# A change to a kernel

A Trainium2 kernel in Tile for eight cores. Each change is traced through the code before it is run; then its result is given, and at the end why.

## The inputs

From the reference program:

~~~python
kernel_name = 'mk_seq_postln_d1_jaxref_r8_9f4dc8'
~~~

The reference program's inputs, by name, type and shape, before any split over the cores:

~~~text
L0_attn_x: bfloat16 [8, 512, 128]
L0_attn_Wq: bfloat16 [128, 128]
L0_attn_Wk: bfloat16 [128, 128]
L0_attn_Wv: bfloat16 [128, 128]
L0_attn_Wb: bfloat16 [128, 4]
L0_attn_conv_q: bfloat16 [128, 1, 4]
L0_attn_conv_k: bfloat16 [128, 1, 4]
L0_attn_conv_v: bfloat16 [128, 1, 4]
L0_attn_g: bfloat16 [32]
L0_attn_Wo: bfloat16 [128, 128]
L0_ffn_gate_w: bfloat16 [64, 128]
L0_ffn_gate_bias: bfloat16 [64]
L0_ffn_Wg: bfloat16 [64, 88, 128]
L0_ffn_Wu: bfloat16 [64, 88, 128]
L0_ffn_Wd: bfloat16 [64, 128, 88]
L0_ffn_Sg: bfloat16 [176, 128]
L0_ffn_Su: bfloat16 [176, 128]
L0_ffn_Sd: bfloat16 [128, 176]
~~~

## The kernel

This version passes the check below. Parts that the changes do not touch are left out, as marked.

~~~python
import numpy as np
from concourse import mybir
import concourse.bass as bass
F = mybir.dt.float32
B = mybir.dt.bfloat16
R = mybir.dt.float32r
I32 = mybir.dt.int32
AF = mybir.ActivationFunctionType
OP = mybir.AluOpType
AX = mybir.AxisListType
class Lazy:
    def __init__(self, buf, chain, ap):
        self.buf, self.chain, self.ap_ = buf, chain, ap
    def _next(self, name, a, k):
        return Lazy(self.buf, self.chain + [(name, a, k)], getattr(self.ap_, name)(*a, **k))
    def __getitem__(self, idx):
        return self._next("__getitem__", (idx,), {})
    def rearrange(self, *a, **k):
        return self._next("rearrange", a, k)
    def bitcast(self, *a):
        return self._next("bitcast", a, {})
    def unsqueeze(self, *a):
        return self._next("unsqueeze", a, {})
    def to_broadcast(self, *a):
        return self._next("to_broadcast", a, {})
    @property
    def shape(self):
        return self.ap_.shape
    @property
    def dtype(self):
        return self.ap_.dtype
    def resolve(self):
        ap = self.buf.cls.phys[self.buf.slot]
        for name, a, k in self.chain:
            ap = getattr(ap, name)(*a, **k)
        return ap
class Buf:
    def __init__(self, cls, group):
        self.cls, self.group, self.slot, self.left = cls, group, None, 0
    def __getitem__(self, idx):
        return Lazy(self, [("__getitem__", (idx,), {})], self.cls.phys[0][idx])
class BufClass:
    def __init__(self, phys, psum, limits=None):
        self.phys, self.psum, self.limits = phys, psum, limits or {}
        self.free = [(0.0, i) for i in range(len(phys))]
        self.used = {}
    def new(self, group="a"):
        return Buf(self, group)
class Op:
    __slots__ = ("alts", "prio", "deps", "bufs", "eng", "end", "start", "idx", "extra", "done", "cls")
def _is_ap(x):
    return isinstance(x, (bass.AP, Lazy))
def _res(x):
    return x.resolve() if isinstance(x, Lazy) else x
def _size(dt):
    return 2 if dt == B else 4
def _n(ap):
    n = 1
    for d in ap.shape[1:]:
        n *= d
    return n
class Sched:
    LAT = {
# ... lines 64 to 69 left out
    def __init__(self, real):
        self.real = real
        self.ops = []
        self.hist = {}
        self.off = 0
        self.cls = 2
        self.avail = {}
    def engine(self, name):
        return Eng(self, (name,))
    def any(self, *names):
        return Eng(self, names)
    def _key(self, ap):
        if isinstance(ap, Lazy):
            return id(ap.buf), [(0, 1 << 30)]
        sz = _size(ap.dtype)
        ps = ap.ap[0][0]
        los = [ap.offset % ps if ps > 1 else 0]
        dims = sorted(([st, n] for st, n in ap.ap[1:] if n > 1 and st), reverse=True)
        while dims and len(los) * dims[0][1] <= 16 and len(dims) > 1:
            st, n = dims.pop(0)
            los = [lo + st * i for lo in los for i in range(n)]
        w = 1 + sum(st * (n - 1) for st, n in dims)
        return ap.tensor.name, [(lo * sz, (lo + w) * sz) for lo in los]
    def add(self, alts, reads, writes, extra=0.0):
        op = Op()
        op.alts, op.prio, op.extra, op.done = alts, len(self.ops) + self.off, extra, False
        op.idx = len(self.ops)
        op.deps = set()
        op.bufs = []
        op.start = 0.0
        op.cls = self.cls
        new = []
        for w, aps in ((False, reads), (True, writes)):
            for ap in aps:
                k, iv = self._key(ap)
                if isinstance(ap, Lazy) and ap.buf not in op.bufs:
                    op.bufs.append(ap.buf)
                    ap.buf.left += 1
                if k in self.avail:
                    op.start = max(op.start, self.avail[k])
                for j, iv2, w2 in self.hist.get(k, ()):
                    if (w or w2) and j not in op.deps and any(l < h2 and l2 < h for l, h in iv for l2, h2 in iv2):
                        op.deps.add(j)
                new.append((k, iv, w))
        for k, iv, w in new:
            self.hist.setdefault(k, []).append((op.idx, iv, w))
        self.ops.append(op)
        return op
    def run(self, filler, t0):
# ... lines 119 to 126 left out
        free = {}
# ... lines 128 to 142 left out
        while avail:
            cand = []
            for i in avail:
# ... lines 146 to 153 left out
                if opts:
                    f, e, r, dur = min(opts)
                    cand.append((max(r, free.get(e, 0.0)), r, o, e, dur))
            assert cand, "buffers are exhausted"
            best = None
            urgent = [(c[1], c[3]) for c in cand if c[2].cls == 0]
            for st, r, o, e, dur in cand:
                if o.cls and any(e == e2 and r2 < st + dur - 0.04 for r2, e2 in urgent):
                    continue
                if best is None or st < best[0] - 0.03:
                    best = (st, r, o, e, dur)
                elif st <= best[0] + 0.03 and o.prio < best[2].prio:
                    best = (st, r, o, e, dur)
            st, r, o, e, dur = best
            if e == "PE" and filler and "PE" in free and st - free["PE"] > 0.25:
# ... lines 169 to 190 left out
        for st, o, e in order:
# ... lines 192 to 197 left out
    def __init__(self, sch, names):
        self.sch, self.names = sch, names
# ... lines 200 to 208 left out
                def fn(nme=nme):
                    m = meth
                    if nme == "ACT" and m == "tensor_copy":
                        m = "copy"
                    f = getattr(self.sch.real[nme], m)
                    return f(*[_res(x) for x in a], **{kk: _res(v) for kk, v in k.items()})
# ... lines 215 to 217 left out
def _psum(x):
    if isinstance(x, Lazy):
        return x.buf.cls.psum
    return x.space == bass.MemoryType.PSUM
def cost(e, meth, out, reads, k):
# ... lines 223 to 233 left out
    if e == "ACT":
        ext = 0.13 if any(_is_ap(v) for kk, v in k.items() if kk in ("scale", "bias")) else 0
        return (51 if ps else 93) / 1000.0 + n / 1200.0 + ext
    if meth == "tensor_copy":
        return 0.1 + n * 1.8 / 1000
    if k.get("op") == OP.pow:
        return 0.66
    return (0.15 if n <= 8 else 0.11) + n * 2.0 / 1000
def input_shard_spec():
    return {
        "L0_attn_x": (("core_a", "core_b", "hbm"), None, None),
        "L0_ffn_Wg": (("core_a", "core_b"), None, None),
        "L0_ffn_Wu": (("core_a", "core_b"), None, None),
        "L0_ffn_Wd": (("core_a", "core_b"), None, None),
    }
def _consts():
    p = np.arange(128)
    i, j = p[:, None], p[None, :]
    ident = (i == j).astype(np.float32)
    m8 = -((i // 8 == j // 8) & (j < i)).astype(np.float32)
    off = -((i // 64 == j // 64) & (i // 8 != j // 8) & (j < i)).astype(np.float32)
    ind = (i // 64 == np.arange(2)[None, :]).astype(np.float32)
    cf = np.concatenate([ident, m8, m8.T, off.T, ind, -ind], 1).astype(np.float32)
    am = ((p % 64)[None, :] <= np.arange(8)[:, None]).astype(np.float32).reshape(8, 128, 1)
    e = np.arange(64)[:, None]
    sel = np.concatenate([(e == 16 * m + p[None, :] // 8) for m in range(4)], 1)
    return cf, am, sel
def kernel(tc, ins, outs):
    nc = tc.nc
    import ml_dtypes
    D = {k.replace("L0_attn_", "").replace("L0_ffn_", ""): v[tuple(slice(None) for _ in v.shape)] for k, v in ins.items()}
    out = outs[0]
    cf_np, am_np, sel_np = _consts()
    cf_d = nc.inline_tensor(cf_np, name="cf_d")
    am_d = nc.inline_tensor(am_np, name="am_d")
    sel_d = nc.inline_tensor(sel_np.astype(ml_dtypes.bfloat16), name="sel_d")
    sch = Sched({"PE": nc.tensor, "DVE": nc.vector, "ACT": nc.scalar, "POOL": nc.gpsimd})
    V, S, P, T = (sch.engine(e) for e in ("DVE", "ACT", "POOL", "PE"))
    VS, VP = sch.any("DVE", "ACT"), sch.any("DVE", "POOL")
    PS = bass.MemoryType.PSUM
    with (
        tc.tile_pool(name="s", bufs=1) as sp,
        tc.tile_pool(name="p", bufs=1, space=PS) as pp,
    ):
        banks = BufClass([pp.tile([128, 512], F, name="bank%d" % i) for i in range(7)], True, {"m": 4})
        Yd = pp.tile([128, 512], F, name="Yd")
        half = BufClass([sp.tile([128, 512], B, name="half%d" % i) for i in range(20)], False)
        tmps = BufClass([sp.tile([128, 512], F, name="tmp%d" % i) for i in range(2)], False)
        def bank(group="a"):
            return banks.new(group)
        def rsqrt(x, n, name, iters=2):
            y = sp.tile([128, n], F, name=name + "y")
            t = sp.tile([128, n], F, name=name + "t")
            V.tensor_scalar(y[:].bitcast(I32), x.bitcast(I32), -0.5, 1597463007.0, op0=OP.mult, op1=OP.add)
            for _ in range(iters):
                V.scalar_tensor_tensor(t[:], y[:], -0.5, y[:], op0=OP.mult, op1=OP.mult)
                V.tensor_tensor(t[:], t[:], x, op=OP.mult)
                V.scalar_tensor_tensor(y[:], t[:], 1.5, y[:], op0=OP.add, op1=OP.mult)
            return y
        x_sb = sp.tile([128, 4, 128], B, name="x_sb")
        nc.sync.dma_start(out=x_sb[:], in_=D["x"][0].rearrange("(i p) h -> p i h", p=128))
        wqkv = sp.tile([128, 3, 128], B, name="wqkv")
        cw = sp.tile([128, 3, 512], B, name="cw")
        for i, (n, c) in enumerate([("Wq", "conv_q"), ("Wk", "conv_k"), ("Wv", "conv_v")]):
            (nc.gpsimd if i == 2 else nc.scalar).dma_start(out=wqkv[:, i], in_=D[n])
            (nc.gpsimd if i == 2 else nc.sync).dma_start(out=cw[:, i], in_=D[c].flatten().partition_broadcast(128))
        wb = sp.tile([128, 4], B, name="wb")
        nc.scalar.dma_start(out=wb[:], in_=D["Wb"])
        cf = sp.tile([128, 516], F, name="cf")
        nc.sync.dma_start(out=cf[:], in_=cf_d[:, :])
        pid = nc.sync.partition_id()
        par = (pid & 1) * 5
        wgu = sp.tile([128, 2, 6, 128], B, name="wgu")
        for g, n in enumerate(["Wg", "Wu"]):
            nc.sync.dma_start(out=wgu[:, g], in_=D[n].rearrange("e (l k) h -> (e l) k h", k=11)[:, bass.ds(par, 6)])
        wd = sp.tile([128, 1408], B, name="wd")
        nc.sync.dma_start(out=wd[:].rearrange("h (e i) -> h e i", e=16), in_=D["Wd"].rearrange("e h i -> h e i"))
        am = sp.tile([128, 1], F, name="am")
        nc.sync.dma_start(out=am[:], in_=am_d[bass.ds(pid, 1), :, :].rearrange("a p o -> p (a o)"))
        wo = sp.tile([128, 128], B, name="wo")
        nc.sync.dma_start(out=wo[:], in_=D["Wo"])
        gB = sp.tile([128, 1], B, name="gB")
        for hh in range(4):
            nc.sync.dma_start(out=gB[32 * hh:32 * hh + 32], in_=D["g"].unsqueeze(1))
        gw = sp.tile([64, 128], B, name="gw")
        nc.sync.dma_start(out=gw[:], in_=D["gate_w"])
        bias = sp.tile([128, 64], B, name="bias")
        nc.sync.dma_start(out=bias[:], in_=D["gate_bias"].partition_broadcast(128))
        sgu = sp.tile([88, 2, 2, 128], B, name="sgu")
        nc.sync.dma_start(out=sgu[:, 0], in_=D["Sg"].rearrange("(a p) h -> p a h", a=2))
        nc.sync.dma_start(out=sgu[:, 1], in_=D["Su"].rearrange("(a p) h -> p a h", a=2))
        sd = sp.tile([128, 176], B, name="sd")
        nc.sync.dma_start(out=sd[:], in_=D["Sd"])
        sel = sp.tile([64, 512], B, name="sel")
        nc.sync.dma_start(out=sel[:], in_=sel_d[:, :])
        idb = sp.tile([128, 128], B, name="idb")
        V.memset(idb[:], 0.0)
        warm = sp.tile([128, 512], B, name="warm")
        V.memset(warm[:], 0.0)
        tl = sp.tile([128, 1], F, name="tl")
        S.activation(tl[:], warm[:, 0:1], AF.Silu)
        P.affine_select(out=idb[:], in_=idb[:], pattern=[[-1, 128]], compare_op=OP.not_equal, fill=1.0, base=0, channel_multiplier=1)
        mhalf = sp.tile([128, 2], F, name="mhalf")
        V.memset(mhalf[:], -0.5)
        idr = sp.tile([128, 128], R, name="idr")
        V.tensor_copy(idr[:], idb[:])
        idr3 = sp.tile([128, 128], R, name="idr3")
        P.tensor_scalar(idr3[:], idb[:], 3.0, None, op0=OP.mult)
        idrm2 = sp.tile([128, 128], R, name="idrm2")
        P.tensor_scalar(idrm2[:], idb[:], -2.0, None, op0=OP.mult)
        filler = lambda: nc.tensor.matmul(Yd[:, 256:512], warm[:, :128], warm[:, :256], start=False, stop=True, skip_group_check=True)
        for _ in range(16):
            T.matmul(Yd[:, 256:512], warm[:, :128], warm[:, :256], start=True, stop=True)
        spar = (nc.gpsimd.partition_id() & 1) * 5
        for t_, v_ in ((x_sb, 3.4), (wqkv, 4.7), (cw, 4.9), (wb, 5.0), (cf, 6.5), (wgu, 8.5), (wd, 10.5), (am, 10.5), (wo, 11.0), (gB, 11.5), (gw, 12.0), (bias, 12.5), (sgu, 13.0), (sd, 13.0), (sel, 13.5)):
            sch.avail[t_[:].tensor.name] = v_
        wf = sp.tile([128, 4, 388], R, name="wf")
        xT = sp.tile([128, 515], R, name="xT")
        V.memset(xT[:, 0:3].bitcast(F), 0.0)
        V.memset(wf[:, 0:3, 384:388].bitcast(F), 0.0)
        xp = bank()[:].bitcast(B)
        for i in range(4):
            T.transpose(xp[:, i * 128:i * 128 + 128], x_sb[:, i], idb[:])
        S.copy(xT[:, 3:515], xp[:, :512])
        for s in range(4):
            VP.tensor_tensor(wf[:, s, 0:384].rearrange("p (i c) -> p i c", i=3), wqkv[:], cw[:].rearrange("p i (c s) -> p i c s", s=4)[:, :, :, s], op=OP.mult)
        V.tensor_copy(wf[:, 3, 384:388], wb[:])
        indr = sp.tile([128, 4], R, name="indr")
        idf = cf[:, 0:128]
        def hb(ap):
            return ap.unsqueeze(3).to_broadcast([128, 2, 4, 32])
        def hv(ap):
            return ap.rearrange("p i (h d) -> p i h d", d=32)
        st = [dict(), dict()]
        def front(h):
            d = st[h]
            qkv = sp.tile([128, 2, 384], F, name="qkv%d" % h)
            bet = sp.tile([128, 2, 4], F, name="bet%d" % h)
            for i in range(2):
                g = 2 * h + i
                pq = bank()
                for s in range(4):
                    T.matmul(pq[:, :388], xT[:, g * 128 + s:g * 128 + s + 128], wf[:, s], start=s == 0, stop=s == 3)
                S.activation(qkv[:, i], pq[:, :384], AF.Silu)
                S.activation(bet[:, i], pq[:, 384:388], AF.Tanh, scale=0.5)
            sq = tmps.new()[:].rearrange("p (i c) -> p i c", i=2)
            ss = sp.tile([128, 2, 8], F, name="ss%d" % h)
            for i in range(2):
                S.activation(sq[:, i], qkv[:, i, 0:256], AF.Square)
                V.tensor_reduce(ss[:, i], sq[:, i].rearrange("p (g d) -> p g d", d=32), axis=AX.X, op=OP.add)
            V.tensor_scalar(bet[:], bet[:], 0.5, 0.5, op0=OP.mult, op1=OP.add)
            rn = rsqrt(ss[:].rearrange("p i g -> p (i g)"), 16, "rn%d" % h)
            rn4 = rn[:].rearrange("p (i w h) -> p i w h", i=2, w=2)
            rb = sp.tile([128, 2, 4], F, name="rb%d" % h)
            V.tensor_tensor(rb[:], rn4[:, :, 1], bet[:], op=OP.mult)
            r0 = sp.tile([128, 2, 512], R, name="r0_%d" % h)
            vk = sp.tile([128, 2, 256], R, name="vk%d" % h)
            k = r0[:, :, 384:512]
            V.tensor_tensor(hv(k), hv(qkv[:, :, 128:256]), hb(rn4[:, :, 1]), op=OP.mult)
            (P if h else V).tensor_tensor(hv(vk[:, :, 128:256]), hv(qkv[:, :, 128:256]), hb(rb[:]), op=OP.mult)
            P.tensor_tensor(hv(vk[:, :, 0:128]), hv(qkv[:, :, 256:384]), hb(bet[:]), op=OP.mult)
            q = sp.tile([128, 2, 128], F, name="q%d" % h)
            P.tensor_tensor(hv(q[:]), hv(qkv[:, :, 0:128]), hb(rn4[:, :, 0]), op=OP.mult)
            qk = tmps.new()[:, 0:256].rearrange("p (i c) -> p i c", i=2)
            P.tensor_tensor(qk[:], q[:], k.bitcast(F), op=OP.mult)
            d.update(r0=r0, vk=vk, q=q, qk=qk)
        def solve(h):
            d = st[h]
            r0, vk = d["r0"], d["vk"]
            d["kk"] = []
            prx = sp.tile([128, 2, 256], R, name="prx%d" % h)
            rs = []
            for i in range(2):
# ... lines 407 to 410 left out
                kt = sp.tile([128, 256], R, name="kt%d" % g)
                S.copy(kt[:], z[:, 0:256])
                A = bank()
# ... lines 414 to 417 left out
                r1 = sp.tile([128, 640], R, name="r1_%d" % g)
                VP.tensor_tensor(r1[:, 512:640], r0[:, i, 128:256].bitcast(F), idf, op=OP.add)
                rs.append(dict(r0=r0[:, i], r1=r1, **{n: sp.tile([128, w], R, name="%s_%d" % (n, g)) for n, w in (("r2", 512), ("r3", 512), ("r4", 384), ("r5", 256))}))
            def mm(o, l, r, a, b):
                T.matmul(o, l, r, start=a, stop=b)
            def evac(dst, src, n, first):
                (S if h else VS).tensor_copy(dst[:, 0:256], src[:, 0:256])
                (S if h else VS).tensor_copy(dst[:, 256:n], src[:, 256:n])
# ... lines 426 to 470 left out
        def side(h):
            d = st[h]
            vk, q, qk, rs = d["vk"], d["q"], d["qk"], d["rs"]
            a1 = sp.tile([128, 2], F, name="a1_%d" % h)
            V.tensor_reduce(a1[:], qk[:], axis=AX.X, op=OP.add)
            a3 = sp.tile([128, 2], F, name="a3_%d" % h)
            a2 = sp.tile([128, 2], F, name="a2_%d" % h)
            P.tensor_scalar(a3[:], a1[:], am[:, 0:1], 3.0, op0=OP.mult, op1=OP.mult)
            P.tensor_scalar(a2[:], a1[:], am[:, 0:1], 2.0, op0=OP.mult, op1=OP.mult)
            avk = sp.tile([128, 2, 256], F, name="avk%d" % h)
            P.tensor_tensor(avk[:], vk[:].bitcast(F), a2[:].unsqueeze(2).to_broadcast([128, 2, 256]), op=OP.mult)
            auw = avk
            for i in range(2):
                z = bank()
                T.matmul(z[:, 0:256], rs[i]["r3"][:, 256:384], vk[:, i], start=True, stop=True)
                V.scalar_tensor_tensor(auw[:, i], z[:, 0:256], a3[:, i:i + 1], avk[:, i], op0=OP.mult, op1=OP.subtract)
            qw = sp.tile([128, 2, 128], F, name="qw%d" % h)
            P.tensor_tensor(qw[:], q[:], auw[:, :, 128:256], op=OP.subtract)
            d.update(auw=auw, qw=qw)
        sc = sp.tile([128, 9], F, name="sc")
        V.memset(sc[:, 0:1], 0.0)
        wog = sp.tile([128, 128], R, name="wog")
        gf = sp.tile([128, 1], F, name="gf")
        gwc = sp.tile([128, 64], F, name="gwc")
        bias1 = sp.tile([128, 64], F, name="bias1")
        def stats(src, nm):
            s_ = sp.tile([128, 2, 6], F, name=nm + "st")
            mv = sp.tile([128, 2, 2], F, name=nm + "mv")
            ve = sp.tile([128, 2], F, name=nm + "ve")
            for i in range(2):
                V.bn_stats(s_[:, i], src[:, i])
                V.bn_aggr(mv[:, i], s_[:, i])
            V.tensor_scalar(ve[:], mv[:, :, 1], 1e-5, None, op0=OP.add)
            r = sp.tile([128, 2], F, name=nm + "r")
            P.tensor_tensor(r[:], ve[:], mhalf[:], op=OP.pow)
            return mv, r
        def back(h):
            d = st[h]
            prx, auw, qw = d["prx"], d["auw"], d["qw"]
            kk = bank()[:, 0:8].rearrange("p (w c) -> p w c", w=2)
            for i in range(2):
                for w in range(2):
                    T.matmul(kk[:, w, 2 * i:2 * i + 2], prx[:, i, w * 128:w * 128 + 128], indr[:, 2 * w:2 * w + 2], start=True, stop=True)
            kw1 = sp.tile([128, 4], F, name="kw1_%d" % h)
            V.tensor_scalar(kw1[:], kk[:, 1], 1.0, None, op0=OP.add)
            V.tensor_tensor_scan(sc[:, 4 * h + 1:4 * h + 5], kw1[:], kk[:, 0], sc[:, 4 * h:4 * h + 1], op0=OP.mult, op1=OP.add)
            scb = sp.tile([128, 4, 64], R, name="scb%d" % h)
            V.tensor_copy(scb[:], sc[:, 4 * h:4 * h + 4].unsqueeze(2).to_broadcast([128, 4, 64]))
            z = bank()
            Sp = z[:, 0:256].rearrange("p (i c) -> p i c", i=2)
            for i in range(2):
                T.matmul(Sp[:, i], scb[:, 2 * i:2 * i + 2].rearrange("p a b -> p (a b)"), idr[:], start=True, stop=True)
            o = sp.tile([128, 2, 128], F, name="o%d" % h)
            V.tensor_tensor(o[:], qw[:], Sp, op=OP.mult)
            (P if h else V).tensor_tensor(o[:], o[:], auw[:, :, 0:128], op=OP.add)
            o2 = tmps.new()[:, 0:256].rearrange("p (i c) -> p i c", i=2)
            S.activation(o2[:], o[:], AF.Square)
            os_ = sp.tile([128, 8], F, name="os%d" % h)
            V.tensor_reduce(os_[:], o2[:].rearrange("p i (g d) -> p (i g) d", d=32), axis=AX.X, op=OP.add)
            V.tensor_scalar(os_[:], os_[:], 1.0 / 32, 1e-5, op0=OP.mult, op1=OP.add)
            orn = rsqrt(os_[:], 8, "orn%d" % h)
            on = sp.tile([128, 2, 128], R, name="on%d" % h)
            (P if h else V).tensor_tensor(hv(on[:]), hv(o[:]), hb(orn[:].rearrange("p (i h) -> p i h", i=2)), op=OP.mult)
            z = bank()
            for i in range(2):
                T.matmul(z[:, i * 128:i * 128 + 128], on[:, i], idr[:], start=True, stop=True)
            oT = sp.tile([128, 256], R, name="oT%d" % h)
            S.copy(oT[:], z[:, 0:256])
            xs = 3 + 256 * h
            z = bank()
            yp = z[:, 0:256].rearrange("p (i c) -> p i c", i=2)
            for i in range(2):
                T.matmul(yp[:, i], xT[:, xs + i * 128:xs + i * 128 + 128], idr[:], start=True, stop=False)
                T.matmul(yp[:, i], oT[:, i * 128:i * 128 + 128], wog[:], start=False, stop=True)
            yt = bank()
            T.matmul(yt[:, 0:256], wog[:], oT[:], start=True, stop=False)
            T.matmul(yt[:, 0:256], idr[:], xT[:, xs:xs + 256], start=False, stop=True)
            yT = sp.tile([128, 256], F, name="yT%d" % h)
            S.copy(yT[:], yt[:, 0:256])
            mv, rs_ = stats(yp, "l1%d" % h)
            x1h = sp.tile([128, 2, 128], B, name="x1h%d" % h)
            nm = sp.tile([128, 2], F, name="nm%d" % h)
            V.scalar_tensor_tensor(nm[:], mv[:, :, 0], -1.0, rs_[:], op0=OP.mult, op1=OP.mult)
            S.activation(x1h[:, 0], yp[:, 0], AF.Identity, bias=nm[:, 0:1], scale=rs_[:, 0:1])
            V.tensor_scalar(x1h[:, 1], yp[:, 1], mv[:, 1, 0:1], rs_[:, 1:2], op0=OP.subtract, op1=OP.mult)
            z = bank()[:].bitcast(B)
            for i in range(2):
                T.transpose(z[:, i * 128:i * 128 + 128], x1h[:, i], idb[:])
            xh = sp.tile([128, 256], B, name="xh%d" % h)
            S.copy(xh[:], z[:, 0:256])
            z = bank()
            lg = z[:, 0:128].rearrange("p (i e) -> p i e", i=2)
            for i in range(2):
                T.matmul(lg[:, i], yT[:, i * 128:i * 128 + 128], gwc[:], start=True, stop=True)
            th = sp.tile([128, 2, 64], F, name="th%d" % h)
# ... lines 566 to 568 left out
        def router(h):
# ... lines 570 to 572 left out
            scr = sp.tile([128, 2, 64], F, name=n("scr"))
            ch = sp.tile([128, 2, 64], F, name=n("ch"))
# ... lines 575 to 577 left out
            hi = sp.tile([128, 16, 4], F, name=n("m1"))
            lo = sp.tile([128, 16, 4], F, name=n("n1"))
# ... lines 580 to 582 left out
            while w > 1:
                w //= 2
                h2 = sp.tile([128, 16, w], F, name=n("h2_%d" % w))
                t2 = sp.tile([128, 16, w], F, name=n("t2_%d" % w))
                l2 = sp.tile([128, 16, w], F, name=n("l2_%d" % w))
# ... lines 588 to 592 left out
            gs = sp.tile([128, 2, 8], F, name=n("gs"))
            V.tensor_tensor(gs[:].rearrange("p i g -> p (i g)").unsqueeze(2), hi[:], lo[:], op=OP.add)
            g8 = sp.tile([128, 2, 8], F, name=n("g8"))
            mk = sp.tile([128, 2, 64], F, name=n("mk"))
            t8 = sp.tile([128, 2, 8], F, name=n("t8"))
            mr = sp.tile([128, 2, 64], F, name=n("mr"))
            wr = sp.tile([128, 2, 64], F, name=n("wr"))
            ws = sp.tile([128, 2], F, name=n("ws"))
# ... lines 601 to 608 left out
            for i in range(2):
                V.scalar_tensor_tensor(wr[:, i], mr[:, i], 1e30, scr[:, i], op0=OP.is_equal, op1=OP.mult, accum_out=ws[:, i:i + 1])
            V.tensor_scalar(ws[:], ws[:], 0.4, 0.8e-20, op0=OP.mult, op1=OP.add)
            wrc = sp.tile([128, 2], F, name=n("wrc"))
            V.reciprocal(wrc[:], ws[:])
            rw = sp.tile([128, 2, 64], B, name=n("rw"))
            for i in range(2):
                V.tensor_scalar(rw[:, i], wr[:, i], wrc[:, i:i + 1], None, op0=OP.mult)
            z = bank()[:].bitcast(B)
            for i in range(2):
                T.transpose(z[:64, i * 128:i * 128 + 128], rw[:, i], idb[:])
            rT = sp.tile([64, 256], B, name=n("rT"))
            V.tensor_copy(rT[:], z[:64, 0:256])
            rwb = sp.tile([128, 4, 256], B, name=n("rwb"))
            for m in range(2):
                z = bank()
                for j in range(2):
                    T.matmul(z[:, j * 256:j * 256 + 256], sel[:, (2 * m + j) * 128:(2 * m + j) * 128 + 128], rT[:], start=True, stop=True)
                dst = rwb[:, 2 * m:2 * m + 2].rearrange("p a b -> p (a b)")
                if m:
                    V.tensor_copy(dst, z[:])
                else:
                    S.copy(dst, z[:])
            d["rwb"] = rwb
        sch.cls = 0
        front(0)
        sch.cls = 1
        front(1)
        sch.cls = 2
        V.tensor_copy(indr[:], cf[:, 512:516])
        snd = sp.tile([128, 3, 6, 128], B, name="snd")
        for g in range(2):
            z = bank()[:].bitcast(B)
            for k in range(6):
                T.transpose(z[:, k * 128:k * 128 + 128], wgu[:, g, k], idb[:])
# ... lines 644 to 646 left out
        wsel = sp.tile([128, 6, 128], B, name="wsel")
# ... lines 648 to 651 left out
        rcv = sp.tile([128, 8, 2304], B, name="rcv")
        def gather(dst, src):
            def go():
                with tc.collective(replica_groups=[list(range(8))], shared_outs=[dst], sems=1) as cc:
                    (recv,) = cc.sems
                    cc.remote_dma_broadcast_einops(dst, src, remote_sem=recv, repeat="R p f -> S p R f")
                    cc.wait_inc(recv, 16, acquire=[dst])
            return go
        sch.add([("POOL", 0.3, gather(rcv[:], snd[:].rearrange("p a k c -> p (a k c)")))], [snd[:]], [rcv[:]], extra=17.0)
        sch.cls = 0
        solve(0)
        side(0)
        sch.cls = 2
        V.tensor_copy(gf[:], gB[:])
        V.tensor_scalar(wog[:], wo[:], gf[:, 0:1], None, op0=OP.mult)
        V.tensor_scalar(bias1[:], bias[:], 2.0, 1.0, op0=OP.mult, op1=OP.add)
        gwm = sp.tile([64, 1], F, name="gwm")
        V.tensor_reduce(gwm[:], gw[:], axis=AX.X, op=OP.add)
        V.tensor_scalar(gwm[:], gwm[:], 0.5 / 128, None, op0=OP.mult)
        gwf = sp.tile([64, 128], F, name="gwf")
        V.tensor_scalar(gwf[:], gw[:], 0.5, gwm[:, 0:1], op0=OP.mult, op1=OP.subtract)
        z = bank()
        T.matmul(z[:, 0:64], gwf[:], idf[:64, :64], start=True, stop=True)
        V.tensor_copy(gwc[:], z[:, 0:64])
        sch.cls = 0
        back(0)
        router(0)
        sch.cls = 2
        z = bank()[:].bitcast(B)
        for a in range(2):
            for g in range(2):
                T.transpose(z[:, (a * 2 + g) * 88:(a * 2 + g) * 88 + 88], sgu[:, g, a], idb[:88, :88])
        sguT = sp.tile([128, 352], B, name="sguT")
# ... lines 685 to 688 left out
        sdT = sp.tile([88, 256], B, name="sdT")
        V.tensor_copy(sdT[:], z[:88, 0:256])
        sch.cls = 1
# ... lines 692 to 701 left out
        oall = sp.tile([128, 2, 8, 256], B, name="oall")
        def moe(h):
            d = st[h]
            xh, rwb = d["xh"], d["rwb"]
            Y = Yd[:, 0:256]
# ... lines 707 to 739 left out
            yT = sp.tile([128, 256], R, name="yo%d" % h)
            S.copy(yT[:], Y)
            z = bank()
            zp = z[:, 0:256].rearrange("p (i c) -> p i c", i=2)
            yv = yT[:].rearrange("h (t i) -> h i t", i=2)
            for i in range(2):
                T.matmul(zp[:, i], yv[:, i], idr[:], start=True, stop=True)
            mv, rs_ = stats(zp, "l2%d" % h)
            ob = sp.tile([128, 2, 128], B, name="ob%d" % h)
            for i in range(2):
                V.tensor_scalar(ob[:, i], zp[:, i], mv[:, i, 0:1], rs_[:, i:i + 1], op0=OP.subtract, op1=OP.mult)
            ov = oall[:, h]
            sch.add([("POOL", 0.3, gather(ov, ob[:].rearrange("p i h -> p (i h)")))], [ob[:]], [ov], extra=4.0)
            sch.add([("SP", 0.1, lambda: nc.sync.dma_start(out=out[:, 256 * h:256 * h + 256].rearrange("b (p t) h -> p b (t h)", p=128), in_=ov))], [ov], [])
        sch.cls = 3
        moe(0)
        moe(1)
        E = mybir.EngineType
# ... lines 758 to 760 left out
~~~

## The check

Each version is built for the chip and then run in the instruction-level simulator with its race detector on. The run must end, and the outputs must be finite and agree with the reference within bounds. A version can fail by a data race, a semaphore race, a deadlock, NaN or inf, wrong values, a read of memory that it has not written, or a refusal by the build. The simulator fills memory that was never written with NaN and refuses most reads of bytes that still belong to an earlier tile. Tile gives a tile its slot at its first write; tiles of one tag take their slots in the order in which the code first writes them, while other ready work may be reordered; a deadlock over slots is found when the kernel is built.

## Change 1, to the kernel above

~~~diff
--- before.py
+++ after.py
@@ -158,7 +158,7 @@
             best = None
             urgent = [(c[1], c[3]) for c in cand if c[2].cls == 0]
             for st, r, o, e, dur in cand:
-                if o.cls and any(e == e2 and r2 < st + dur - 0.04 for r2, e2 in urgent):
+                if o.cls and any(e == e2 and r2 < st + dur - 0.15 for r2, e2 in urgent):
                     continue
                 if best is None or st < best[0] - 0.03:
                     best = (st, r, o, e, dur)
@@ -237,7 +237,7 @@
     if meth == "tensor_copy":
         return 0.1 + n * 1.8 / 1000
     if k.get("op") == OP.pow:
-        return 0.66
+        return 0.38 + 0.14 * n
     return (0.15 if n <= 8 else 0.11) + n * 2.0 / 1000
 def input_shard_spec():
     return {
@@ -255,18 +255,14 @@
     ind = (i // 64 == np.arange(2)[None, :]).astype(np.float32)
     cf = np.concatenate([ident, m8, m8.T, off.T, ind, -ind], 1).astype(np.float32)
     am = ((p % 64)[None, :] <= np.arange(8)[:, None]).astype(np.float32).reshape(8, 128, 1)
-    e = np.arange(64)[:, None]
-    sel = np.concatenate([(e == 16 * m + p[None, :] // 8) for m in range(4)], 1)
-    return cf, am, sel
+    return cf, am
 def kernel(tc, ins, outs):
     nc = tc.nc
-    import ml_dtypes
     D = {k.replace("L0_attn_", "").replace("L0_ffn_", ""): v[tuple(slice(None) for _ in v.shape)] for k, v in ins.items()}
     out = outs[0]
-    cf_np, am_np, sel_np = _consts()
+    cf_np, am_np = _consts()
     cf_d = nc.inline_tensor(cf_np, name="cf_d")
     am_d = nc.inline_tensor(am_np, name="am_d")
-    sel_d = nc.inline_tensor(sel_np.astype(ml_dtypes.bfloat16), name="sel_d")
     sch = Sched({"PE": nc.tensor, "DVE": nc.vector, "ACT": nc.scalar, "POOL": nc.gpsimd})
     V, S, P, T = (sch.engine(e) for e in ("DVE", "ACT", "POOL", "PE"))
     VS, VP = sch.any("DVE", "ACT"), sch.any("DVE", "POOL")
@@ -275,7 +271,7 @@
         tc.tile_pool(name="s", bufs=1) as sp,
         tc.tile_pool(name="p", bufs=1, space=PS) as pp,
     ):
-        banks = BufClass([pp.tile([128, 512], F, name="bank%d" % i) for i in range(7)], True, {"m": 4})
+        banks = BufClass([pp.tile([128, 512], F, name="bank%d" % i) for i in range(7)], True, {"m": 6})
         Yd = pp.tile([128, 512], F, name="Yd")
         half = BufClass([sp.tile([128, 512], B, name="half%d" % i) for i in range(20)], False)
         tmps = BufClass([sp.tile([128, 512], F, name="tmp%d" % i) for i in range(2)], False)
@@ -292,13 +288,18 @@
             return y
         x_sb = sp.tile([128, 4, 128], B, name="x_sb")
         nc.sync.dma_start(out=x_sb[:], in_=D["x"][0].rearrange("(i p) h -> p i h", p=128))
-        wqkv = sp.tile([128, 3, 128], B, name="wqkv")
-        cw = sp.tile([128, 3, 512], B, name="cw")
-        for i, (n, c) in enumerate([("Wq", "conv_q"), ("Wk", "conv_k"), ("Wv", "conv_v")]):
-            (nc.gpsimd if i == 2 else nc.scalar).dma_start(out=wqkv[:, i], in_=D[n])
-            (nc.gpsimd if i == 2 else nc.sync).dma_start(out=cw[:, i], in_=D[c].flatten().partition_broadcast(128))
+        wk = sp.tile([128, 128], B, name="wk")
+        ck = sp.tile([128, 512], B, name="ck")
+        nc.scalar.dma_start(out=wk[:], in_=D["Wk"])
+        nc.sync.dma_start(out=ck[:], in_=D["conv_k"].flatten().partition_broadcast(128))
         wb = sp.tile([128, 4], B, name="wb")
         nc.scalar.dma_start(out=wb[:], in_=D["Wb"])
+        wqv = sp.tile([128, 2, 128], B, name="wqv")
+        cqv = sp.tile([128, 2, 512], B, name="cqv")
+        nc.gpsimd.dma_start(out=wqv[:, 1], in_=D["Wv"])
+        nc.gpsimd.dma_start(out=cqv[:, 1], in_=D["conv_v"].flatten().partition_broadcast(128))
+        nc.sync.dma_start(out=wqv[:, 0], in_=D["Wq"])
+        nc.sync.dma_start(out=cqv[:, 0], in_=D["conv_q"].flatten().partition_broadcast(128))
         cf = sp.tile([128, 516], F, name="cf")
         nc.sync.dma_start(out=cf[:], in_=cf_d[:, :])
         pid = nc.sync.partition_id()
@@ -324,8 +325,6 @@
         nc.sync.dma_start(out=sgu[:, 1], in_=D["Su"].rearrange("(a p) h -> p a h", a=2))
         sd = sp.tile([128, 176], B, name="sd")
         nc.sync.dma_start(out=sd[:], in_=D["Sd"])
-        sel = sp.tile([64, 512], B, name="sel")
-        nc.sync.dma_start(out=sel[:], in_=sel_d[:, :])
         idb = sp.tile([128, 128], B, name="idb")
         V.memset(idb[:], 0.0)
         warm = sp.tile([128, 512], B, name="warm")
@@ -333,10 +332,14 @@
         tl = sp.tile([128, 1], F, name="tl")
         S.activation(tl[:], warm[:, 0:1], AF.Silu)
         P.affine_select(out=idb[:], in_=idb[:], pattern=[[-1, 128]], compare_op=OP.not_equal, fill=1.0, base=0, channel_multiplier=1)
-        mhalf = sp.tile([128, 2], F, name="mhalf")
+        mhalf = sp.tile([128, 8], F, name="mhalf")
         V.memset(mhalf[:], -0.5)
         idr = sp.tile([128, 128], R, name="idr")
         V.tensor_copy(idr[:], idb[:])
+        lnb = sp.tile([128, 1], F, name="lnb")
+        V.memset(lnb[:], float(np.sqrt(1e-5 / 128)))
+        icr = sp.tile([128, 128], R, name="icr")
+        P.tensor_scalar(icr[:], idb[:], 1.0 / 128, None, op0=OP.subtract)
         idr3 = sp.tile([128, 128], R, name="idr3")
         P.tensor_scalar(idr3[:], idb[:], 3.0, None, op0=OP.mult)
         idrm2 = sp.tile([128, 128], R, name="idrm2")
@@ -345,19 +348,22 @@
         for _ in range(16):
             T.matmul(Yd[:, 256:512], warm[:, :128], warm[:, :256], start=True, stop=True)
         spar = (nc.gpsimd.partition_id() & 1) * 5
-        for t_, v_ in ((x_sb, 3.4), (wqkv, 4.7), (cw, 4.9), (wb, 5.0), (cf, 6.5), (wgu, 8.5), (wd, 10.5), (am, 10.5), (wo, 11.0), (gB, 11.5), (gw, 12.0), (bias, 12.5), (sgu, 13.0), (sd, 13.0), (sel, 13.5)):
+        for t_, v_ in ((x_sb, 3.4), (wk, 4.5), (ck, 4.5), (wb, 5.0), (wqv, 5.5), (cqv, 5.5), (cf, 6.5), (wgu, 8.5), (wd, 10.5), (am, 10.5), (wo, 11.0), (gB, 11.5), (gw, 12.0), (bias, 12.5), (sgu, 13.0), (sd, 13.0)):
             sch.avail[t_[:].tensor.name] = v_
-        wf = sp.tile([128, 4, 388], R, name="wf")
+        wfk = sp.tile([128, 4, 132], R, name="wfk")
+        wfq = sp.tile([128, 4, 256], R, name="wfq")
         xT = sp.tile([128, 515], R, name="xT")
         V.memset(xT[:, 0:3].bitcast(F), 0.0)
-        V.memset(wf[:, 0:3, 384:388].bitcast(F), 0.0)
+        V.memset(wfk[:, 0:3, 128:132].bitcast(F), 0.0)
         xp = bank()[:].bitcast(B)
         for i in range(4):
             T.transpose(xp[:, i * 128:i * 128 + 128], x_sb[:, i], idb[:])
-        S.copy(xT[:, 3:515], xp[:, :512])
-        for s in range(4):
-            VP.tensor_tensor(wf[:, s, 0:384].rearrange("p (i c) -> p i c", i=3), wqkv[:], cw[:].rearrange("p i (c s) -> p i c s", s=4)[:, :, :, s], op=OP.mult)
-        V.tensor_copy(wf[:, 3, 384:388], wb[:])
+        S.copy(xT[:, 3:259], xp[:, :256])
+        VS.tensor_copy(xT[:, 259:515], xp[:, 256:512])
+        ckv = ck[:].rearrange("p (c s) -> p s c", s=4)
+        for j in range(2):
+            VP.tensor_tensor(wfk[:, 2 * j:2 * j + 2, 0:128], wk[:].unsqueeze(1).to_broadcast([128, 2, 128]), ckv[:, 2 * j:2 * j + 2], op=OP.mult)
+        V.tensor_copy(wfk[:, 3, 128:132], wb[:])
         indr = sp.tile([128, 4], R, name="indr")
         idf = cf[:, 0:128]
         def hb(ap):
@@ -365,38 +371,53 @@
         def hv(ap):
             return ap.rearrange("p i (h d) -> p i h d", d=32)
         st = [dict(), dict()]
-        def front(h):
+        def front_k(h):
             d = st[h]
-            qkv = sp.tile([128, 2, 384], F, name="qkv%d" % h)
+            kx = sp.tile([128, 2, 128], F, name="kx%d" % h)
             bet = sp.tile([128, 2, 4], F, name="bet%d" % h)
+            pk = bank()[:, 0:264].rearrange("p (i c) -> p i c", i=2)
             for i in range(2):
                 g = 2 * h + i
-                pq = bank()
                 for s in range(4):
-                    T.matmul(pq[:, :388], xT[:, g * 128 + s:g * 128 + s + 128], wf[:, s], start=s == 0, stop=s == 3)
-                S.activation(qkv[:, i], pq[:, :384], AF.Silu)
-                S.activation(bet[:, i], pq[:, 384:388], AF.Tanh, scale=0.5)
-            sq = tmps.new()[:].rearrange("p (i c) -> p i c", i=2)
-            ss = sp.tile([128, 2, 8], F, name="ss%d" % h)
-            for i in range(2):
-                S.activation(sq[:, i], qkv[:, i, 0:256], AF.Square)
-                V.tensor_reduce(ss[:, i], sq[:, i].rearrange("p (g d) -> p g d", d=32), axis=AX.X, op=OP.add)
+                    T.matmul(pk[:, i], xT[:, g * 128 + s:g * 128 + s + 128], wfk[:, s], start=s == 0, stop=s == 3)
+            S.activation(kx[:], pk[:, :, 0:128], AF.Silu)
+            sq = tmps.new()[:, 0:256].rearrange("p (i c) -> p i c", i=2)
+            S.activation(sq, kx[:], AF.Square)
+            S.activation(bet[:], pk[:, :, 128:132], AF.Tanh, scale=0.5)
+            ss = sp.tile([128, 8], F, name="ssk%d" % h)
+            V.tensor_reduce(ss[:], sq.rearrange("p i (g d) -> p (i g) d", d=32), axis=AX.X, op=OP.add)
             V.tensor_scalar(bet[:], bet[:], 0.5, 0.5, op0=OP.mult, op1=OP.add)
-            rn = rsqrt(ss[:].rearrange("p i g -> p (i g)"), 16, "rn%d" % h)
-            rn4 = rn[:].rearrange("p (i w h) -> p i w h", i=2, w=2)
+            rk = rsqrt(ss[:], 8, "rk%d" % h)[:].rearrange("p (i h) -> p i h", i=2)
             rb = sp.tile([128, 2, 4], F, name="rb%d" % h)
-            V.tensor_tensor(rb[:], rn4[:, :, 1], bet[:], op=OP.mult)
             r0 = sp.tile([128, 2, 512], R, name="r0_%d" % h)
             vk = sp.tile([128, 2, 256], R, name="vk%d" % h)
             k = r0[:, :, 384:512]
-            V.tensor_tensor(hv(k), hv(qkv[:, :, 128:256]), hb(rn4[:, :, 1]), op=OP.mult)
-            (P if h else V).tensor_tensor(hv(vk[:, :, 128:256]), hv(qkv[:, :, 128:256]), hb(rb[:]), op=OP.mult)
-            P.tensor_tensor(hv(vk[:, :, 0:128]), hv(qkv[:, :, 256:384]), hb(bet[:]), op=OP.mult)
+            V.tensor_tensor(rb[:], rk, bet[:], op=OP.mult)
+            V.tensor_tensor(hv(k), hv(kx[:]), hb(rk), op=OP.mult)
+            (P if h else V).tensor_tensor(hv(vk[:, :, 128:256]), hv(kx[:]), hb(rb[:]), op=OP.mult)
+            d.update(r0=r0, vk=vk, bet=bet, k=k)
+        def front_qv(h):
+            d = st[h]
+            vk, bet, k = d["vk"], d["bet"], d["k"]
+            qv = sp.tile([128, 2, 256], F, name="qv%d" % h)
+            pq = bank()[:].rearrange("p (i c) -> p i c", i=2)
+            for i in range(2):
+                g = 2 * h + i
+                for s in range(4):
+                    T.matmul(pq[:, i], xT[:, g * 128 + s:g * 128 + s + 128], wfq[:, s], start=s == 0, stop=s == 3)
+            S.activation(qv[:], pq, AF.Silu)
+            sq = tmps.new()[:, 0:256].rearrange("p (i c) -> p i c", i=2)
+            S.activation(sq, qv[:, :, 0:128], AF.Square)
+            ss = sp.tile([128, 8], F, name="ssq%d" % h)
+            V.tensor_reduce(ss[:], sq.rearrange("p i (g d) -> p (i g) d", d=32), axis=AX.X, op=OP.add)
+            rq = sp.tile([128, 8], F, name="rq%d" % h)
+            P.tensor_tensor(rq[:], ss[:], mhalf[:], op=OP.pow)
+            P.tensor_tensor(hv(vk[:, :, 0:128]), hv(qv[:, :, 128:256]), hb(bet[:]), op=OP.mult)
             q = sp.tile([128, 2, 128], F, name="q%d" % h)
-            P.tensor_tensor(hv(q[:]), hv(qkv[:, :, 0:128]), hb(rn4[:, :, 0]), op=OP.mult)
+            P.tensor_tensor(hv(q[:]), hv(qv[:, :, 0:128]), hb(rq[:].rearrange("p (i h) -> p i h", i=2)), op=OP.mult)
             qk = tmps.new()[:, 0:256].rearrange("p (i c) -> p i c", i=2)
             P.tensor_tensor(qk[:], q[:], k.bitcast(F), op=OP.mult)
-            d.update(r0=r0, vk=vk, q=q, qk=qk)
+            d.update(q=q, qk=qk)
         def solve(h):
             d = st[h]
             r0, vk = d["r0"], d["vk"]
@@ -487,23 +508,23 @@
             qw = sp.tile([128, 2, 128], F, name="qw%d" % h)
             P.tensor_tensor(qw[:], q[:], auw[:, :, 128:256], op=OP.subtract)
             d.update(auw=auw, qw=qw)
-        sc = sp.tile([128, 9], F, name="sc")
-        V.memset(sc[:, 0:1], 0.0)
+        sc = sp.tile([128, 9], R, name="sc")
+        V.memset(sc[:, 0:1].bitcast(F), 0.0)
+        osq = [sp.tile([128, 8, 33], F, name="osq%d" % h) for h in range(2)]
+        for h in range(2):
+            P.memset(osq[h][:, :, 32:33], 1e-5)
+        junk = [sp.tile([128, 128], B, name="junk%d" % i) for i in range(2)]
         wog = sp.tile([128, 128], R, name="wog")
         gf = sp.tile([128, 1], F, name="gf")
         gwc = sp.tile([128, 64], F, name="gwc")
         bias1 = sp.tile([128, 64], F, name="bias1")
-        def stats(src, nm):
-            s_ = sp.tile([128, 2, 6], F, name=nm + "st")
-            mv = sp.tile([128, 2, 2], F, name=nm + "mv")
+        def rstd(src, nm):
             ve = sp.tile([128, 2], F, name=nm + "ve")
             for i in range(2):
-                V.bn_stats(s_[:, i], src[:, i])
-                V.bn_aggr(mv[:, i], s_[:, i])
-            V.tensor_scalar(ve[:], mv[:, :, 1], 1e-5, None, op0=OP.add)
+                S.activation(junk[i][:], src[:, i], AF.Square, bias=lnb[:, 0:1], scale=float(128 ** -0.5), accum_out=ve[:, i:i + 1])
             r = sp.tile([128, 2], F, name=nm + "r")
-            P.tensor_tensor(r[:], ve[:], mhalf[:], op=OP.pow)
-            return mv, r
+            P.tensor_tensor(r[:], ve[:], mhalf[:, 0:2], op=OP.pow)
+            return r
         def back(h):
             d = st[h]
             prx, auw, qw = d["prx"], d["auw"], d["qw"]
@@ -513,21 +534,19 @@
                     T.matmul(kk[:, w, 2 * i:2 * i + 2], prx[:, i, w * 128:w * 128 + 128], indr[:, 2 * w:2 * w + 2], start=True, stop=True)
             kw1 = sp.tile([128, 4], F, name="kw1_%d" % h)
             V.tensor_scalar(kw1[:], kk[:, 1], 1.0, None, op0=OP.add)
-            V.tensor_tensor_scan(sc[:, 4 * h + 1:4 * h + 5], kw1[:], kk[:, 0], sc[:, 4 * h:4 * h + 1], op0=OP.mult, op1=OP.add)
-            scb = sp.tile([128, 4, 64], R, name="scb%d" % h)
-            V.tensor_copy(scb[:], sc[:, 4 * h:4 * h + 4].unsqueeze(2).to_broadcast([128, 4, 64]))
+            V.tensor_tensor_scan(sc[:, 4 * h + 1:4 * h + 5], kw1[:], kk[:, 0], sc[:, 4 * h:4 * h + 1].bitcast(F), op0=OP.mult, op1=OP.add)
             z = bank()
             Sp = z[:, 0:256].rearrange("p (i c) -> p i c", i=2)
             for i in range(2):
-                T.matmul(Sp[:, i], scb[:, 2 * i:2 * i + 2].rearrange("p a b -> p (a b)"), idr[:], start=True, stop=True)
+                for j in range(2):
+                    c = 4 * h + 2 * i + j
+                    T.matmul(Sp[64 * j:64 * j + 64, i], sc[:, c:c + 1].to_broadcast([128, 64]), idr[:], start=True, stop=True)
             o = sp.tile([128, 2, 128], F, name="o%d" % h)
             V.tensor_tensor(o[:], qw[:], Sp, op=OP.mult)
             (P if h else V).tensor_tensor(o[:], o[:], auw[:, :, 0:128], op=OP.add)
-            o2 = tmps.new()[:, 0:256].rearrange("p (i c) -> p i c", i=2)
-            S.activation(o2[:], o[:], AF.Square)
+            S.activation(osq[h][:, :, 0:32], o[:].rearrange("p i (g d) -> p (i g) d", d=32), AF.Square, scale=float(32 ** -0.5))
             os_ = sp.tile([128, 8], F, name="os%d" % h)
-            V.tensor_reduce(os_[:], o2[:].rearrange("p i (g d) -> p (i g) d", d=32), axis=AX.X, op=OP.add)
-            V.tensor_scalar(os_[:], os_[:], 1.0 / 32, 1e-5, op0=OP.mult, op1=OP.add)
+            V.tensor_reduce(os_[:], osq[h][:], axis=AX.X, op=OP.add)
             orn = rsqrt(os_[:], 8, "orn%d" % h)
             on = sp.tile([128, 2, 128], R, name="on%d" % h)
             (P if h else V).tensor_tensor(hv(on[:]), hv(o[:]), hb(orn[:].rearrange("p (i h) -> p i h", i=2)), op=OP.mult)
@@ -540,19 +559,17 @@
             z = bank()
             yp = z[:, 0:256].rearrange("p (i c) -> p i c", i=2)
             for i in range(2):
-                T.matmul(yp[:, i], xT[:, xs + i * 128:xs + i * 128 + 128], idr[:], start=True, stop=False)
+                T.matmul(yp[:, i], xT[:, xs + i * 128:xs + i * 128 + 128], icr[:], start=True, stop=False)
                 T.matmul(yp[:, i], oT[:, i * 128:i * 128 + 128], wog[:], start=False, stop=True)
             yt = bank()
             T.matmul(yt[:, 0:256], wog[:], oT[:], start=True, stop=False)
-            T.matmul(yt[:, 0:256], idr[:], xT[:, xs:xs + 256], start=False, stop=True)
+            T.matmul(yt[:, 0:256], icr[:], xT[:, xs:xs + 256], start=False, stop=True)
             yT = sp.tile([128, 256], F, name="yT%d" % h)
             S.copy(yT[:], yt[:, 0:256])
-            mv, rs_ = stats(yp, "l1%d" % h)
+            rs_ = rstd(yp, "l1%d" % h)
             x1h = sp.tile([128, 2, 128], B, name="x1h%d" % h)
-            nm = sp.tile([128, 2], F, name="nm%d" % h)
-            V.scalar_tensor_tensor(nm[:], mv[:, :, 0], -1.0, rs_[:], op0=OP.mult, op1=OP.mult)
-            S.activation(x1h[:, 0], yp[:, 0], AF.Identity, bias=nm[:, 0:1], scale=rs_[:, 0:1])
-            V.tensor_scalar(x1h[:, 1], yp[:, 1], mv[:, 1, 0:1], rs_[:, 1:2], op0=OP.subtract, op1=OP.mult)
+            S.activation(x1h[:, 0], yp[:, 0], AF.Copy, scale=rs_[:, 0:1])
+            V.tensor_scalar(x1h[:, 1], yp[:, 1], rs_[:, 1:2], None, op0=OP.mult)
             z = bank()[:].bitcast(B)
             for i in range(2):
                 T.transpose(z[:, i * 128:i * 128 + 128], x1h[:, i], idb[:])
@@ -611,19 +628,16 @@
             V.tensor_scalar(ws[:], ws[:], 0.4, 0.8e-20, op0=OP.mult, op1=OP.add)
             wrc = sp.tile([128, 2], F, name=n("wrc"))
             V.reciprocal(wrc[:], ws[:])
-            rw = sp.tile([128, 2, 64], B, name=n("rw"))
-            for i in range(2):
-                V.tensor_scalar(rw[:, i], wr[:, i], wrc[:, i:i + 1], None, op0=OP.mult)
-            z = bank()[:].bitcast(B)
-            for i in range(2):
-                T.transpose(z[:64, i * 128:i * 128 + 128], rw[:, i], idb[:])
-            rT = sp.tile([64, 256], B, name=n("rT"))
-            V.tensor_copy(rT[:], z[:64, 0:256])
-            rwb = sp.tile([128, 4, 256], B, name=n("rwb"))
+            rw = sp.tile([128, 2, 512], B, name=n("rw"))
+            for i in range(2):
+                V.tensor_scalar(rw[:, i].rearrange("p (e r) -> p e r", r=8), wr[:, i].unsqueeze(2).to_broadcast([128, 64, 8]), wrc[:, i:i + 1], None, op0=OP.mult)
+            rwb = sp.tile([128, 4, 256], B, name="rwb%d" % h)
             for m in range(2):
                 z = bank()
                 for j in range(2):
-                    T.matmul(z[:, j * 256:j * 256 + 256], sel[:, (2 * m + j) * 128:(2 * m + j) * 128 + 128], rT[:], start=True, stop=True)
+                    for i in range(2):
+                        c = 128 * (2 * m + j)
+                        T.matmul(z[:, j * 256 + i * 128:j * 256 + i * 128 + 128], rw[:, i, c:c + 128], idb[:], start=True, stop=True)
                 dst = rwb[:, 2 * m:2 * m + 2].rearrange("p a b -> p (a b)")
                 if m:
                     V.tensor_copy(dst, z[:])
@@ -631,9 +645,13 @@
                     S.copy(dst, z[:])
             d["rwb"] = rwb
         sch.cls = 0
-        front(0)
+        front_k(0)
         sch.cls = 1
-        front(1)
+        for j in range(4):
+            VP.tensor_tensor(wfq[:, j].rearrange("p (i c) -> p i c", i=2), wqv[:], cqv[:].rearrange("p i (c s) -> p i c s", s=4)[:, :, :, j], op=OP.mult)
+        front_qv(0)
+        front_k(1)
+        front_qv(1)
         sch.cls = 2
         V.tensor_copy(indr[:], cf[:, 512:516])
         snd = sp.tile([128, 3, 6, 128], B, name="snd")
@@ -663,16 +681,14 @@
         side(0)
         sch.cls = 2
         V.tensor_copy(gf[:], gB[:])
-        V.tensor_scalar(wog[:], wo[:], gf[:, 0:1], None, op0=OP.mult)
+        gm = sp.tile([128, 1], F, name="gm")
+        V.tensor_reduce(gm[:], wo[:], axis=AX.X, op=OP.add)
+        V.tensor_scalar(gm[:], gm[:], gf[:, 0:1], 1.0 / 128, op0=OP.mult, op1=OP.mult)
+        V.tensor_scalar(wog[:], wo[:], gf[:, 0:1], gm[:, 0:1], op0=OP.mult, op1=OP.subtract)
         V.tensor_scalar(bias1[:], bias[:], 2.0, 1.0, op0=OP.mult, op1=OP.add)
-        gwm = sp.tile([64, 1], F, name="gwm")
-        V.tensor_reduce(gwm[:], gw[:], axis=AX.X, op=OP.add)
-        V.tensor_scalar(gwm[:], gwm[:], 0.5 / 128, None, op0=OP.mult)
-        gwf = sp.tile([64, 128], F, name="gwf")
-        V.tensor_scalar(gwf[:], gw[:], 0.5, gwm[:, 0:1], op0=OP.mult, op1=OP.subtract)
-        z = bank()
-        T.matmul(z[:, 0:64], gwf[:], idf[:64, :64], start=True, stop=True)
-        V.tensor_copy(gwc[:], z[:, 0:64])
+        z = bank()[:].bitcast(B)
+        T.transpose(z[:, 0:64], gw[:], idb[:64, :64])
+        V.tensor_scalar(gwc[:], z[:, 0:64], 0.5, None, op0=OP.mult)
         sch.cls = 0
         back(0)
         router(0)
@@ -743,11 +759,11 @@
             zp = z[:, 0:256].rearrange("p (i c) -> p i c", i=2)
             yv = yT[:].rearrange("h (t i) -> h i t", i=2)
             for i in range(2):
-                T.matmul(zp[:, i], yv[:, i], idr[:], start=True, stop=True)
-            mv, rs_ = stats(zp, "l2%d" % h)
+                T.matmul(zp[:, i], yv[:, i], icr[:], start=True, stop=True)
+            rs_ = rstd(zp, "l2%d" % h)
             ob = sp.tile([128, 2, 128], B, name="ob%d" % h)
-            for i in range(2):
-                V.tensor_scalar(ob[:, i], zp[:, i], mv[:, i, 0:1], rs_[:, i:i + 1], op0=OP.subtract, op1=OP.mult)
+            S.activation(ob[:, 0], zp[:, 0], AF.Copy, scale=rs_[:, 0:1])
+            V.tensor_scalar(ob[:, 1], zp[:, 1], rs_[:, 1:2], None, op0=OP.mult)
             ov = oall[:, h]
             sch.add([("POOL", 0.3, gather(ov, ob[:].rearrange("p i h -> p (i h)")))], [ob[:]], [ov], extra=4.0)
             sch.add([("SP", 0.1, lambda: nc.sync.dma_start(out=out[:, 256 * h:256 * h + 256].rearrange("b (p t) h -> p b (t h)", p=128), in_=ov))], [ov], [])
~~~

### Trace

1. Hunks in diff order.
- Scheduler slack 0.04→0.15; `pow` cost by `n`.
- `sel`, `sel_d` and the `ml_dtypes` import go.
- PSUM limit `"m"` 4→6 of 7 banks.
- `wqkv`/`cw` split into `wk`, `ck`, `wqv`, `cqv`; queues rearranged.
- `mhalf` widened to 8; new `lnb`, `icr`.
- `wf` becomes `wfk` [128,4,132] and `wfq` [128,4,256]; the `xT` copy is halved.
- `front` becomes `front_k` and `front_qv`.
- `sc` becomes R; `osq`, `junk` are new; `stats` becomes `rstd`.
- `back`: `scb` removed, Sp from four half-height matmuls, centred `yp`/`yt`.
- `router`: `rw` repeated 8 times, transposed by matmul with `idb`.
- `wog` centred, `gwc` by bf16 transpose; the tail of `moe` uses `icr` and `rstd`.

2. Do the new loads cover what is read? `wk[:]` and `ck[:]` are whole-tile DMAs. `wqv[:, 1]`, `cqv[:, 1]` come from GpSimd; `wqv[:, 0]`, `cqv[:, 0]` from sync. `wfk`: j=0 writes taps 0:2, j=1 taps 2:4, columns 0:128. Columns 128:132 are zeroed for taps 0..2 and taken from `wb` for tap 3. All 4×132 are written. `wfq[:, j]` for j=0..3 fills 256 columns each, q first and v second, as `qv[:, :, 0:128]` and `qv[:, :, 128:256]` read them. `xT` is 0:3, 3:259, 259:515, whole.

3. Can two accumulation groups in one bank damage each other? `pk` holds i=0 at columns 0:132 and i=1 at 132:264, 1056 bytes of one 2 KiB bank; `pq` fills 512 columns. The Trainium skill's PSUM page says `first_mm` clears bits over the whole bank, so interleaving would lose sums. `_key` returns `id(ap.buf), [(0, 1 << 30)]` for a Lazy, so every write to that bank depends on the one before. Group 0 ends with s=3 before group 1 starts with s=0. That dependency keeps the sums.

4. Can the two `tmps` slots run out? Per half: `sq` of k, `sq` of q, then `qk`. Each `sq` dies at its reduce; `qk` lives until `a1`. With `qk` of half 0 held, half 1 still has a slot for each short `sq`, and `a1` of half 0 needs only `qk`. `back` no longer takes a slot. No circular need shows.

5. Is the norm of q the same? Old: two Newton steps on `ss`. New: `P.tensor_tensor(rq[:], ss[:], mhalf[:], op=OP.pow)`, shapes [128,8] all round, every column of `mhalf` set to -0.5. All operands are in SBUF, legal for GpSimd. The value is ss^-0.5.

6. Does `rstd` equal the old rstd? With scale 128^-0.5 and bias sqrt(1e-5/128), the sum over 128 of (x·s+b)² is mean(x²) + 2sbΣx + 1e-5. Σx must be zero. `icr` is I − 1/128, so xT through it is centred. `wog` = wo·g − g·rowsum/128, so each row sums to zero over the outputs. Both parts of `yp` are centred, and `zp` goes through `icr`. The formula holds. `ve` is written whole by the accumulator before `pow` reads it, provided `accum_out` counts as a write; `__getattr__` is left out. The old `ws` chain also relied on `accum_out`.

7. Does `gwc` still match? The centring moved into `yT`, so the weight needs only 0.5·gwᵀ. `T.transpose(z[:, 0:64], gw[:], idb[:64, :64])`: bf16 in and out, 64 columns, an even unit-step run. Good.

8. Router: `rw[:, i]` is [128,512], column 8e+r holding expert e. The matmul with `rw[:, i, c:c+128]` as stationary gives row p the expert (c+p)/8 = 16·(2m+j)+p//8, which is what `sel` selected. For m=0, j=0 that is experts 0..15; for m=1, j=1, 48..63. Columns j·256+i·128 end at 512, one bank. The values agree.

9. `osq`: column 32 is 1e-5 from `P.memset`, columns 0:32 are (o·32^-0.5)². The reduce over 33 gives the mean plus 1e-5. Same quantity, all bytes written.

10. `sc` and Sp. The scan writes `sc[:, 4h+1:4h+5]`, column 0 is memset; for h=0 the columns read are 0..3, for h=1 4..7. Each is written first. By value, out[m,n] = Σ sc[p,c]·I[p,n] = sc[n,c], as before.

11. Is the matmul form legal? `T.matmul(Sp[64 * j:64 * j + 64, i], sc[:, c:c + 1].to_broadcast([128, 64]), idr[:], start=True, stop=True)`. Both inputs are float32r. At j=0 the output is partitions 0:64, at j=1 it is 64:128. The old form had a 128-column stationary and output from partition 0. The TensorE page ties the column tile to the output's start partition, so j=1 is a column tile at 64, needing only the upper two column groups. The PSUM page says float32r matmuls force `col_grp=0xf`, all four groups. A float32r matmul that must take every column group cannot also be a column tile starting at 64.

12. Does another line avoid that? Nothing bitcasts `sc` or `idr` to F here, and `bf16` is not used. The other printed float32r matmuls all write from partition 0, among them `kk`, `yp`, `yt`, `zp`, `pk`, `pq`. The same instruction at j=1 occurs for i=0 and 1. So the operand rule is met by no closing line; whether the builder has the check is not printed.

13. The bank limit: six of seven banks may go to `"m"`. `yp` and `yt` can be taken in turn, since `rstd` needs only `yp`. `moe`, `solve` and `run` are partly left out, so no fault is shown.

14. Weighing. The arithmetic rewrites hold. The one access without a closing line is the float32r matmul into partitions 64:128, which conflicts with the forced column groups and would be met at build, on every schedule. The forecast is a refusal by the build, with real doubt because the check itself is not visible.

Verdict before the run: the build refuses it (chance of passing: 39 in 100).

### Result

The version passed the check.

## Why change 1 passed

A near version was refused by the build:

~~~text
AssertionError: matmul: the stationary operand (lhsT) lowers to [[9, 128], [1, 2], [0, 64]], which must be a [K, M] pattern with exactly one free dimension (got 3 dims including the partition dim); slice or rearrange lhsT so its free dims merge (the compiler back end: "RHS AP can only have one free dimension")
~~~

From that version to this one:

~~~diff
--- before.py
+++ after.py
@@ -539,5 +539,7 @@
             Sp = z[:, 0:256].rearrange("p (i c) -> p i c", i=2)
             for i in range(2):
-                T.matmul(Sp[:, i], sc[:, 4 * h + 2 * i:4 * h + 2 * i + 2].unsqueeze(2).to_broadcast([128, 2, 64]), idr[:], start=True, stop=True)
+                for j in range(2):
+                    c = 4 * h + 2 * i + j
+                    T.matmul(Sp[64 * j:64 * j + 64, i], sc[:, c:c + 1].to_broadcast([128, 64]), idr[:], start=True, stop=True)
             o = sp.tile([128, 2, 128], F, name="o%d" % h)
             V.tensor_tensor(o[:], qw[:], Sp, op=OP.mult)
@@ -627,7 +629,7 @@
             wrc = sp.tile([128, 2], F, name=n("wrc"))
             V.reciprocal(wrc[:], ws[:])
-            rw = sp.tile([128, 2, 64], B, name=n("rw"))
-            for i in range(2):
-                V.tensor_scalar(rw[:, i], wr[:, i], wrc[:, i:i + 1], None, op0=OP.mult)
+            rw = sp.tile([128, 2, 512], B, name=n("rw"))
+            for i in range(2):
+                V.tensor_scalar(rw[:, i].rearrange("p (e r) -> p e r", r=8), wr[:, i].unsqueeze(2).to_broadcast([128, 64, 8]), wrc[:, i:i + 1], None, op0=OP.mult)
             rwb = sp.tile([128, 4, 256], B, name="rwb%d" % h)
             for m in range(2):
@@ -635,6 +637,6 @@
                 for j in range(2):
                     for i in range(2):
-                        c = 16 * (2 * m + j)
-                        T.matmul(z[:, j * 256 + i * 128:j * 256 + i * 128 + 128], rw[:, i, c:c + 16].unsqueeze(2).to_broadcast([128, 16, 8]), idb[:], start=True, stop=True)
+                        c = 128 * (2 * m + j)
+                        T.matmul(z[:, j * 256 + i * 128:j * 256 + i * 128 + 128], rw[:, i, c:c + 128], idb[:], start=True, stop=True)
                 dst = rwb[:, 2 * m:2 * m + 2].rearrange("p a b -> p (a b)")
                 if m:
~~~

The stationary operand of the new matmuls could most easily have broken the build. The message gives the rule: `lhsT` must lower to a [K, M] pattern with exactly one free dimension.

In the near version, `sc[:, 4 * h + 2 * i:4 * h + 2 * i + 2].unsqueeze(2).to_broadcast([128, 2, 64])` lowered to [[9, 128], [1, 2], [0, 64]]. Steps 1 and 0 cannot merge. In the passing version, `sc[:, c:c + 1].to_broadcast([128, 64])` leaves one free dimension of step 0 and count 64. The loop over `j` places the two 64-row halves with `Sp[64 * j:64 * j + 64, i]`, which together cover the 128 rows of one old matmul. Each writes with `start=True, stop=True`, so no partial sum is open to lose.

The router had the same form: `rw[:, i, c:c + 16].unsqueeze(2).to_broadcast([128, 16, 8])` has two unmergeable free dimensions. It would likely be refused next (not run on its own). Now the Vector write materialises the eight copies into 512 columns, and `rw[:, i, c:c + 128]` is one contiguous run. Before the change, `scb` was a real copy whose `p a b -> p (a b)` view merged.

The trace in hindsight. Step 11 went wrong. It quoted the right line, `T.matmul(Sp[64 * j:64 * j + 64, i], sc[:, c:c + 1].to_broadcast([128, 64]), idr[:], start=True, stop=True)`, but turned a remark into a refusal. The PSUM page mentions that float32r forces `col_grp=0xf` while describing which partitions `first_mm` clears, and adds that trn2 follows the written quadrants rather than `col_grp`. The TensorE page lists 0/32/64/96 as start partitions. The build accepted the line; how a chip runs it was not run.

Step 14 then treated an inference as an unclosed rule. Step 12 had only shown that the other float32r outputs start at 0, which is no rule.

Neither step 8 nor step 11 counted the free dimensions of the stationary operand. Step 8 checked `rw[:, i, c:c+128]` for values only. The printed shapes give one free dimension in both places.

To carry over. When a materialised copy feeding a matmul is replaced by a broadcast view, write out the lowered pattern of the stationary operand and count its free dimensions after merging. Do not turn a page's remark about which PSUM bits are cleared into a ban on an output position.
